# A change to a kernel

A Trainium2 kernel in raw Bass. Each change is traced through the code before it is run; then its result is given, and at the end why.

## The inputs

From the reference program:

~~~python
kernel_name = 'mk_decoder_preln_d2_seqx_r8_e65f01'
~~~

The reference program's inputs, by name, type and shape:

~~~text
x: float32 [16, 128, 128]
ctx_1024: float32 [16, 128, 128]
L0_attn_q_heads: float32 [128, 128]
L0_attn_k_heads: float32 [128, 128]
L0_attn_v_heads: float32 [128, 128]
L0_attn_output_proj: float32 [128, 128]
L0_xattn_Wq: float32 [128, 512]
L0_xattn_Wk: float32 [128, 512]
L0_xattn_Wv: float32 [128, 512]
L0_xattn_Wo: float32 [512, 128]
L0_xattn_bo: float32 [128]
L0_ffn_weight: float32 [128, 128]
L1_attn_Wqkv: float32 [384, 128]
L1_attn_Wout: float32 [128, 128]
L1_xattn_Q: float32 [128, 16, 64]
L1_xattn_K: float32 [128, 16, 64]
L1_xattn_V: float32 [128, 16, 64]
L1_xattn_O: float32 [128, 16, 64]
L1_ffn_gate_w: float32 [128, 8]
L1_ffn_gate_b: float32 [8]
L1_ffn_expert_w: float32 [8, 128, 128]
L1_ffn_expert_b: float32 [8, 128]
~~~

## The kernel

This version passes the check below. Parts that the changes do not touch are left out, as marked.

~~~python
from contextlib import ExitStack
import math
import concourse.bass as bass
from concourse import mybir
F32 = mybir.dt.float32
BF16 = mybir.dt.bfloat16
FP16 = mybir.dt.float16
ALU = mybir.AluOpType
ACT = mybir.ActivationFunctionType
AX_X = mybir.AxisListType.X
P = 128
NSEQ = 16
SH, SD = 16, 8
XD = 64
GH = 4
GN = GH * P
EXPERTS = 8
# ... lines 18 to 22 left out
ROUND = 1.5 * 2.0 ** 23
CLIP = 10.0
SHIFT = 7 * math.log(2.0)
# ... lines 26 to 36 stand in the diff
        def sb(name, shape, dt=F32):
            return ctx.enter_context(nc.sbuf_tensor(f"{name}_{n}", shape, dt))
        def bank(name):
            return ctx.enter_context(nc.psum_tensor(f"{name}_{n}", [P, 512], F32))
        def counter(name, per):
            self.per[name] = per
            return ctx.enter_context(nc.semaphore(f"{name}_{n}"))
        self.n, self.per = n, {}
        self.heads = heads = (8, 16)[n]
        self.chunks = heads // 8
        self.pairs = heads // 2
        self.units_max = SH // GH if n == 0 else 0
        self.cross_units = heads // GH
        units = SH // GH + self.cross_units
        self.x_in = sb("x_in", [P, P])
        self.x1 = sb("x1", [P, P])
        self.x2 = sb("x2", [P, P])
        self.x_out = sb("x_out", [P, P])
        self.c_in = sb("c_in", [P, P])
        self.cT = sb("cT", [P, P])
# ... lines 57 to 60 left out
        self.xn = sb("xn", [P, P])
        self.xnT = sb("xnT", [P, P])
# ... lines 63 to 65 left out
        self.v_self = sb("v_self", [P, SH, 3, SD + 1])
        self.v_cross = sb("v_cross", [P, heads, 3, XD + 1])
        self.k_pad = sb("k_pad", [P, heads, P])
        self.qT = sb("qT", [P, self.pairs, P])
# ... lines 70 to 76 left out
        self.attnT = sb("attnT", [P, self.pairs, P])
        self.S1, self.S2, self.O, self.X = bank("S1"), bank("S2"), bank("O"), bank("X")
        with_max = self.units_max + self.cross_units
        self.loaded = counter("loaded", 2 if n == 0 else 1)
        self.bank_full = counter("bank_full", len(FILLS[n]))
        self.bank_free = counter("bank_free", sum(FILLS[n].values()))
# ... lines 83 to 88 left out
        self.v_parts = counter("v_parts", self.chunks + 1)
        self.s1_full = counter("s1_full", with_max)
        self.max_ready = counter("max_ready", with_max)
        self.max_parts = counter("max_parts", with_max)
        self.s2_full = counter("s2_full", units)
        self.w_ready = counter("w_ready", units)
        self.low_ready = counter("low_ready", units)
# ... lines 96 to 101 stand in the diff
            self.stored = counter("stored", 16)
    def at(self, name, i, n):
        return i * self.per[name] + n
    def filled(self, i, name):
        return self.at("bank_full", i, list(FILLS[self.n]).index(name) + 1)
    def emptied_before(self, i, name):
        return self.at("bank_free", i, sum(list(FILLS[self.n].values())[:list(FILLS[self.n]).index(name)]))
    def emptied(self, i, name):
        return self.emptied_before(i, name) + FILLS[self.n][name]
# ... lines 111 to 115 left out
def decoder(nc, t, out):
    ctx = ExitStack()
    with ctx:
# ... lines 119 to 129 left out
        shift = sb("shift", [P, 1])
# ... lines 131 to 140 left out
        wt = {}
# ... lines 142 to 151 left out
        wt["m_w"] = sb("m_w", [P, EXPERTS, P])
        wt["m_g"] = sb("m_g", [P, EXPERTS])
        wt["m_gb"] = sb("m_gb", [P, EXPERTS])
        wt["m_b"] = sb("m_b", [EXPERTS, P])
        L0, L1 = Layer(nc, ctx, 0), Layer(nc, ctx, 1)
        L0.qk_w, L0.sv_w, L0.so_w, L0.q_w, L0.k_w, L0.v_w, L0.o_w = (
            wt[x] for x in ("a_qk", "a_v", "a_o", "b_q", "b_k", "b_v", "b_o"))
        L1.qk_w, L1.sv_w, L1.so_w, L1.q_w, L1.k_w, L1.v_w, L1.o_w = (
            wt[x] for x in ("d_qk", "d_v", "d_o", "e_q", "e_k", "e_v", "e_o"))
# ... lines 161 to 178 left out
        g_weight = sb("g_weight", [P, EXPERTS])
        g_weightT = sb("g_weightT", [EXPERTS, P])
        mix = sb("mix", [P, 2, P])
# ... lines 182 to 204 left out
        def steps(n):
            for _ in range(n):
                yield
        @block.sync
        def _(sp):
            sp.dma_start(x_all[:, 0, :], t["x"][:, 0, :]).then_inc(in_first, 16)
            sp.dma_start(c_all[:, 0, :], t["ctx"][:, 0, :]).then_inc(in_first, 16)
            for name in FIRST:
                sp.dma_start(wt[name][:], t[name]).then_inc(in_first, 16)
            sp.dma_start(x_all[:, 1:, :], t["x"][:, 1:, :]).then_inc(in_rest, 16)
            sp.dma_start(c_all[:, 1:, :], t["ctx"][:, 1:, :]).then_inc(in_rest, 16)
            for name in REST:
                sp.dma_start(wt[name][:], t[name]).then_inc(in_rest, 16)
            def stack(L, i):
                sp.wait_ge(L.qk_parts, L.at("qk_parts", i, 1))
                for term, parts in enumerate(TERMS):
                    for side in range(2):
                        sp.dma_start(L.stack[SD * term:SD * (term + 1), side, :, :],
                                     L.qk_cut[:, parts[side], side, :]).then_inc(L.stacked, 16)
            def layer0(i):
                yield from steps(2)
                stack(L0, i)
                yield
# ... lines 228 to 234 stand in the diff
            sp.wait_ge(consts, N_CONSTS)
            run(sp, layer0, layer1)
            sp.wait_ge(L1.stored, 16 * NSEQ)
        @block.gpsimd
        def _(pool):
            pool.memset(minus_half[:], -0.5).then_inc(consts, 1)
            pool.memset(shift[:], SHIFT).then_inc(consts, 1)
# ... lines 242 to 250 left out
            pool.drain()
# ... lines 252 to 255 left out
            pool.affine_select(out=mask_qk[:], in_=mask_qk[:], compare_op=ALU.is_ge, fill=MASKED, base=0,
                               pattern=[[0, GH], [-1, P]], channel_multiplier=1).then_inc(consts, 1)
            pool.affine_select(out=mask_kq[:], in_=mask_kq[:], compare_op=ALU.is_ge, fill=MASKED, base=0,
                               pattern=[[0, GH], [1, P]], channel_multiplier=-1).then_inc(consts, 1)
            for L in (L0, L1):
                pool.memset(L.stack[:], 0.0).then_inc(consts, 1)
                pool.memset(L.k_pad[:], 0.0).then_inc(consts, 1)
                pool.memset(L.v_self[:, :, 0, SD:SD + 1], 1.0).then_inc(consts, 1)
                pool.memset(L.v_cross[:, :, 0, XD:XD + 1], 1.0).then_inc(consts, 1)
            def copy(dst, src, one):
                pool.tensor_tensor(dst, src, one, ALU.mult)
            def load_x(i):
                pool.drain()
                if not isinstance(i, int) or i > 0:
                    pool.wait_ge(L0.bank_free, L0.emptied(i - 1, "self_y"))
                copy(tick[:], eps[:], ones[:, 0:1])
                pool.tensor_copy(L0.x_in[:], x_all[:, i, :]).then_inc(L0.loaded, 1)
            def load_c(L, i):
                pool.drain()
                if not isinstance(i, int) or i > 0:
                    pool.wait_ge(L.bank_full, L.filled(i - 1, "ctxT"))
                copy(tick[:], eps[:], ones[:, 0:1])
                pool.tensor_copy(L.c_in[:], c_all[:, i, :]).then_inc(L.loaded, 1)
            def rstd(L, i, k):
                pool.wait_ge(L.stats_ready, L.at("stats_ready", i, k))
                pool.tensor_tensor(L.var_eps[:], L.mean_var[:, 1:2], eps[:], ALU.add)
                pool.drain()
                pool.tensor_tensor(L.rstd[:], L.var_eps[:], minus_half[:], ALU.pow)\
                    .then_inc(L.rstd_ready, 1)
            def cut_qk(L, i):
                pool.wait_ge(L.bank_free, L.emptied(i, "self_qk"))
                copy(L.qk_cut[:, 1, :, :], L.qk_rest[:], ones[:].unsqueeze(1).broadcast_to([P, 2, P]))
                pool.drain()
                pool.tensor_tensor(L.qk_cut[:, 2, :, :], L.qk_rest[:], L.qk_cut[:, 1, :, :],
                                   ALU.subtract).then_inc(L.qk_parts, 1)
            def cut_v(L, i, fill, v, width, h0, h1):
                high = v_halves(v, 3, width)
                pool.wait_ge(L.bank_free, L.emptied(i, fill))
                pool.tensor_tensor(v[:, h0:h1, 1, 0:width], v[:, h0:h1, 0, 0:width],
                                   high[:, h0:h1, 0, 0:width], ALU.subtract)
                pool.drain()
                pool.tensor_tensor(v[:, h0:h1, 2, 0:width], v[:, h0:h1, 1, 0:width],
                                   high[:, h0:h1, 1, 0:width], ALU.subtract).then_inc(L.v_parts, 1)
            def cut_max(L, i, u):
                b = u % 2
                pool.wait_ge(L.max_ready, L.at("max_ready", i, u + 1))
                copy(L.max_cut[:, b, 0, :], L.neg_max[:, b, :], ones[:, 0:GH])
# ... lines 303 to 312 stand in the diff
                    pool.wait_ge(in_rest, N_REST)
                load_x(i)
                load_c(L0, i)
# ... lines 316 to 327 stand in the diff
                yield from units(L0, i, 4, 2)
                yield
                rstd(L0, i, 3)
                yield from steps(3)
            def layer1(i):
                load_c(L1, i)
# ... lines 334 to 352 stand in the diff
        def _(act):
            def take(L, i, fill, dst, src, signal=None):
                act.wait_ge(L.bank_full, L.filled(i, fill))
                act.activation(dst, src, ACT.Copy).then_inc((signal or L.bank_free), 1)
            def self_qk(L, i):
                take(L, i, "self_qk", L.qk_cut[:, 0, :, :],
                     L.X[:, 0:2 * P].rearrange("p (s n) -> p s n", s=2), L.qk_high)
            def even_keys(L, i, c):
                take(L, i, f"cross_k{c}", L.k_pad[0:XD, 8 * c:8 * c + 8:2, :],
                     L.X[0:XD, :].rearrange("p (c n) -> p c n", c=4))
            def values(L, i, fill, v, width, h0, h1):
                take(L, i, fill, v[:, h0:h1, 0, 0:width],
                     L.X[:, 0:(h1 - h0) * width].rearrange("p (h w) -> p h w", w=width))
            def four(L, i, fill, dst, c):
                take(L, i, fill, dst[:, 4 * c:4 * c + 4, :], L.X[:].rearrange("p (c n) -> p c n", c=4))
            def exps(L, i, u, scale, **bias):
# ... lines 369 to 443 stand in the diff
        def _(dve):
            def ternary_weights():
                dve.wait_ge(in_rest, N_REST)
                dve.tensor_reduce(t_abs[:], wt["f_w"][:], AX_X, ALU.add, apply_absolute_value=True)\
# ... lines 448 to 450 left out
                dve.drain()
                dve.reciprocal(t_rec[:], t_scale[:])
                dve.drain()
                dve.tensor_scalar(t_unit[:], wt["f_w"][:], t_rec[:], ROUND, ALU.mult, ALU.add)
                dve.drain()
                dve.tensor_scalar(t_round[:], t_unit[:], -ROUND, 1.0, ALU.add, ALU.min)
                dve.drain()
                dve.tensor_scalar(ternary[:], t_round[:], -1.0, None, ALU.max).then_inc(t_ready, 1)
            def stats(L, i, x):
                dve.bn_stats(L.moments[:], x[:])
                dve.drain()
                dve.bn_aggr(L.mean_var[:], L.moments[:]).then_inc(L.stats_ready, 1)
            def normalise(L, i, k, x):
                dve.wait_ge(L.rstd_ready, L.at("rstd_ready", i, k))
                return dve.tensor_scalar(L.xn[:], x[:], L.mean_var[:, 0:1], L.rstd[:], ALU.subtract, ALU.mult)
            def qk_rest(L, i):
                dve.wait_ge(L.qk_high, L.at("qk_high", i, 1))
                dve.tensor_tensor(L.qk_rest[:], L.X[:, 0:2 * P].rearrange("p (s n) -> p s n", s=2),
                                  L.qk_cut[:, 0, :, :], ALU.subtract).then_inc(L.bank_free, 1)
            def odd_keys(L, i, c):
                dve.wait_ge(L.bank_full, L.filled(i, f"cross_k{c}"))
                dve.tensor_copy(L.k_pad[XD:P, 8 * c + 1:8 * c + 8:2, :],
                                L.X[XD:P, :].rearrange("p (c n) -> p c n", c=4)).then_inc(L.bank_free, 1)
            def row_max(L, i, m):
                dve.wait_ge(L.s1_full, L.at("s1_full", i, m + 1))
                dve.tensor_reduce(L.neg_max[:, m % 2, :], L.S1[:].rearrange("p (h k) -> p h k", h=GH),
                                  AX_X, ALU.max, negate=True).then_inc(L.max_ready, 1)
            def low(L, i, u, clipped=False):
                w = L.w[u % 2]
                dve.wait_ge(L.w_ready, L.at("w_ready", i, u + 1))
                if clipped:
                    w4 = w[:].rearrange("p (h q) -> p h q", h=GH)
                    dve.scalar_tensor_tensor(out=w4, in0=w4, scalar=W_LOW,
                                             in1=w_bound[:].unsqueeze(1).broadcast_to([P, GH, P]),
                                             op0=ALU.max, op1=ALU.min)
                    dve.drain()
                dve.tensor_tensor(L.w_low[u % 2][:], w[:], halves(w[:]), ALU.subtract)\
                    .then_inc(L.low_ready, 1)
            def self_attn(L, i):
                dve.wait_ge(L.pv_done, L.at("pv_done", i, SH // GH))
                dve.tensor_reduce(L.o_sum[:],
                                  L.O[:, 0:SH * 3 * (SD + 1)].rearrange("p (h s w) -> p h w s", s=3, w=SD + 1),
                                  AX_X, ALU.add).then_inc(L.o_free, 1)
                dve.drain()
                dve.reciprocal(L.o_rec[:], L.o_sum[:, :, SD])
                dve.drain()
                dve.tensor_tensor(L.attn[:, 0:P].rearrange("p (h w) -> p h w", w=SD), L.o_sum[:, :, 0:SD],
                                  L.o_rec[:].unsqueeze(2).broadcast_to([P, SH, SD]), ALU.mult)\
                    .then_inc(L.row_ready, 1)
            def cross_attn(L, i, u):
                o = L.O[:, 0:GH * (XD + 1)].rearrange("p (h w) -> p h w", w=XD + 1)
                dve.wait_ge(L.pv_done, L.at("pv_done", i, SH // GH + u + 1))
                dve.reciprocal(L.o_rec[:, 0:GH], o[:, :, XD])
                dve.drain()
                dve.tensor_tensor(L.attn[:, GH * XD * u:GH * XD * (u + 1)].rearrange("p (h w) -> p h w", w=XD),
                                  o[:, :, 0:XD], L.o_rec[:, 0:GH].unsqueeze(2).broadcast_to([P, GH, XD]),
# ... lines 507 to 519 stand in the diff
                dve.tensor_tensor(x[:], L.X[:, 0:P], old[:], ALU.add).then_inc(L.bank_free, 1)
            def quantise(i):
                dve.drain()
                dve.tensor_reduce(a_max[:], L0.xn[:], AX_X, ALU.max, apply_absolute_value=True)
                dve.drain()
                dve.tensor_scalar(a_scale[:], a_max[:], Q_EPS, None, ALU.add)
                dve.drain()
                dve.reciprocal(a_rec[:], a_scale[:])
                dve.tensor_scalar(y_scale[:], a_scale[:], t_scale[:], 1.0 / Q_MAX, ALU.mult, ALU.mult)
                dve.drain()
                dve.tensor_scalar(a_unit[:], L0.xn[:], a_rec[:], Q_MAX, ALU.mult, ALU.mult)
                dve.drain()
                dve.tensor_scalar(a_clip[:], a_unit[:], Q_MAX, -Q_MAX - 1, ALU.min, ALU.max)
                dve.drain()
                dve.tensor_scalar(a_int[:], a_clip[:], ROUND, -ROUND, ALU.add, ALU.add)\
                    .then_inc(L0.row_ready, 1)
            def layer0(i):
                dve.wait_ge(L0.loaded, L0.at("loaded", i, 1))
                stats(L0, i, L0.x_in)
                yield
# ... lines 540 to 555 stand in the diff
                stats(L0, i, L0.x1)
                yield
                normalise(L0, i, 2, L0.x1).then_inc(L0.row_ready, 1)
                yield from steps(2)
                yield from cross_units(L0, i, 4)
# ... lines 561 to 564 left out
                dve.drain()
                dve.tensor_tensor(L0.x2[:], L0.x2[:], wt["b_bias"][:], ALU.add)
                dve.drain()
# ... lines 568 to 572 left out
                dve.wait_ge(L0.bank_full, L0.filled(i, "ffn_y"))
                dve.scalar_tensor_tensor(out=L0.x_out[:], in0=L0.X[:, 0:P], scalar=y_scale[:], in1=L0.x2[:],
                                         op0=ALU.mult, op1=ALU.add).then_inc(L0.bank_free, 1)
                yield
            def gate_logits(i):
                dve.wait_ge(L1.bank_full, L1.filled(i, "gate"))
                dve.tensor_tensor(logits[:], L1.X[:, 0:EXPERTS], wt["m_gb"][:], ALU.add)\
                    .then_inc(L1.bank_free, 1)
                dve.drain()
                dve.tensor_reduce(g_negmax[:], logits[:], AX_X, ALU.max, negate=True)\
                    .then_inc(L1.gate_in, 1)
            def gate_weights(i):
                dve.wait_ge(L1.gate_exp, L1.at("gate_exp", i, 1))
                dve.reciprocal(g_rec[:], g_sum[:])
                dve.drain()
                dve.tensor_scalar(g_soft[:], g_exp[:], g_rec[:], None, ALU.mult)
                dve.drain()
                dve.scalar_tensor_tensor(out=g_kept[:], in0=g_soft[:], scalar=THRESHOLD, in1=g_soft[:],
                                         op0=ALU.is_ge, op1=ALU.mult, accum_out=g_keptsum[:])
                dve.drain()
                dve.scalar_tensor_tensor(out=g_guarded[:], in0=g_keptsum[:], scalar=0.0, in1=g_keptsum[:],
                                         op0=ALU.is_equal, op1=ALU.add)
                dve.drain()
                dve.reciprocal(g_rec2[:], g_guarded[:])
# ... lines 597 to 637 stand in the diff
                yield
                normalise(L1, i, 3, L1.x2).then_inc(L1.row_ready, 1)
                yield
# ... lines 641 to 651 stand in the diff
                    .then_inc(L1.bank_free, 1)
                dve.drain()
# ... lines 654 to 659 left out
        def _(pe):
            def transpose_row(L, i, name, k, src, rows=P, eye=None, dst=None):
                pe.wait_ge(L.bank_free, L.emptied_before(i, name))
                pe.wait_ge(L.row_ready, L.at("row_ready", i, k))
                pe.transpose(L.X[0:rows, 0:P] if dst is None else dst, src, ident[:] if eye is None else eye).then_inc(L.bank_full, 1)
            def context(L, i):
                pe.wait_ge(L.bank_free, L.emptied_before(i, "ctxT"))
                pe.wait_ge(L.loaded, L.at("loaded", i, 2 if L.n == 0 else 1))
                pe.transpose(L.X[:, 0:P], L.c_in[:], ident[:]).then_inc(L.bank_full, 1)
            def self_qk(L, i):
                pe.wait_ge(L.bank_free, L.emptied_before(i, "self_qk"))
                pe.wait_ge(L.bank_free, L.emptied(i, "self_xT"))
                for s in range(2):
                    last = pe.matmul(L.X[:, P * s:P * (s + 1)], L.qk_w[:, s, :], L.xnT[:], start=True, stop=True)
                last.then_inc(L.bank_full, 1)
            def self_v(L, i):
                pe.wait_ge(L.bank_free, L.emptied_before(i, "self_v"))
                pe.matmul(L.X[:, 0:P], L.xnT[:], L.sv_w[:], start=True, stop=True).then_inc(L.bank_full, 1)
            def four_pairs(L, i, name, w, c, xT):
                pe.wait_ge(L.bank_free, L.emptied_before(i, name))
                for k in range(4):
                    col = P * (4 * c + k)
                    last = pe.matmul(L.X[:, P * k:P * (k + 1)], w[:, col:col + P], xT[:], start=True, stop=True)
                last.then_inc(L.bank_full, 1)
            def cross_v(L, i, c):
                pe.wait_ge(L.bank_free, L.emptied_before(i, f"cross_v{c}"))
                pe.matmul(L.X[:], L.cT[:], L.v_w[:, 512 * c:512 * (c + 1)], start=True, stop=True).then_inc(L.bank_full, 1)
            def free_s1(L, i, m):
                pe.wait_ge(L.max_ready, L.at("max_ready", i, m))
            def self_scores1(L, i, u):
                if u == 0:
                    pe.wait_ge(L.stacked, L.at("stacked", i, L.per["stacked"]))
                free_s1(L, i, u)
                pe.matmul(L.S1[:], ident_b[:], mask_qk[:].rearrange("p h k -> p (h k)"), start=True, stop=False)
                for k in range(GH):
                    h = GH * u + k
                    last = pe.matmul(L.S1[:, P * k:P * (k + 1)], L.stack[:, 0, h, :], L.stack[:, 1, h, :],
                                     start=False, stop=k == GH - 1)
                last.then_inc(L.s1_full, 1)
            def take_max(L, k, u, stop):
                for part in range(2):
                    last = pe.matmul(L.S2[:, P * k:P * (k + 1)],
# ... lines 702 to 704 left out
            def self_scores2(L, i, u, masked):
                if u == 0:
                    pe.wait_ge(L.stacked, L.at("stacked", i, L.per["stacked"]))
                pe.wait_ge(L.w_ready, L.at("w_ready", i, u))
                if masked:
                    pe.wait_ge(L.max_parts, L.at("max_parts", i, u + 1))
                    pe.matmul(L.S2[:], ident_b[:], mask_kq[:].rearrange("p h q -> p (h q)"), start=True, stop=False)
                for k in range(GH):
                    h = GH * u + k
                    last = pe.matmul(L.S2[:, P * k:P * (k + 1)], L.stack[:, 1, h, :], L.stack[:, 0, h, :],
                                     start=not masked, stop=not masked)
                    if masked:
                        last = take_max(L, k, u, k == GH - 1)
                last.then_inc(L.s2_full, 1)
            def self_pv(L, i, u):
                W1 = SD + 1
# ... lines 721 to 727 stand in the diff
                    at = 3 * W1 * h
                    pe.matmul(L.O[:, at:at + 3 * W1], halves(L.w[u % 2][:])[:, P * k:P * (k + 1)],
                              high[:, h, :], start=True, stop=False)
                    last = pe.matmul(L.O[:, at:at + 2 * W1], L.w_low[u % 2][:, P * k:P * (k + 1)],
# ... lines 732 to 739 stand in the diff
                    last = pe.matmul(L.S1[:, 2 * P * pair:2 * P * (pair + 1)], L.qT[:, c, :],
                                     L.k_pad[:, 2 * c:2 * c + 2, :].rearrange("p h k -> p (h k)"),
                                     start=True, stop=True)
                last.then_inc(L.s1_full, 1)
            def cross_scores2(L, i, u, m):
                pe.wait_ge(L.w_ready, L.at("w_ready", i, SH // GH + u))
                pe.wait_ge(L.max_parts, L.at("max_parts", i, m + 1))
                for k in range(GH):
                    h = GH * u + k
                    pe.matmul(L.S2[:, P * k:P * (k + 1)], L.k_pad[:, h, :], L.qT[:, h // 2, :],
                              start=True, stop=False)
                    last = take_max(L, k, m, True)
                last.then_inc(L.s2_full, 1)
            def cross_pv(L, i, u):
                W1 = XD + 1
                high = v_halves(L.v_cross, 3, XD)
# ... lines 756 to 761 stand in the diff
                    w = halves(L.w[b][:])[:, P * k:P * (k + 1)]
                    w_low = L.w_low[b][:, P * k:P * (k + 1)]
                    for s in range(3):
                        pe.matmul(o, w, high[:, h, s, :], start=s == 0, stop=False)
# ... lines 766 to 781 stand in the diff
                for k in range(4):
                    col = P * (4 * c + k)
                    last = pe.transpose(L.X[:, P * k:P * (k + 1)], L.attn[:, col:col + P], ident[:])
                last.then_inc(L.bank_full, 1)
            def project(L, i, name, n, w):
                pe.wait_ge(L.bank_free, L.emptied_before(i, name))
                for c in range(n):
# ... lines 789 to 815 stand in the diff
                project(L0, i, "self_y", 1, lambda c: L0.so_w[:])
                yield
                transpose_row(L0, i, "cross_xT", 3, L0.xn[:])
# ... lines 819 to 825 stand in the diff
                transpose_four(L0, i, 0)
                yield
                project(L0, i, "cross_y", 4, lambda c: L0.o_w[:, c, :])
                yield
                transpose_row(L0, i, "ffn_xT", 4, a_int[:], eye=ident_b[:], dst=L0.X[:].bitcast(BF16)[:, 0:P])
                yield
                pe.wait_ge(L0.bank_free, L0.emptied_before(i, "ffn_y"))
                if isinstance(i, int) and i == 0:
                    pe.wait_ge(t_ready, 1)
# ... lines 835 to 859 stand in the diff
                project(L1, i, "self_y", 1, lambda c: L1.so_w[:])
# ... lines 861 to 893 stand in the diff
            pe.wait_ge(const_b, 1)
            run(pe, layer0, layer1)
def kernel(**inputs):
    import numpy as np
    import concourse.bacc as bacc
    from concourse.bass_utils import run_bass_kernel_spmd
# ... lines 900 to 937 left out
~~~

## The check

Each version is built for the chip and then run in the instruction-level simulator with its race detector on. The run must end, and the outputs must be finite and agree with the reference within bounds. A version can fail by a data race, a semaphore race, a deadlock, NaN or inf, wrong values, a read of memory that it has not written, or a refusal by the build. The simulator fills memory that was never written with NaN and refuses most reads of bytes that still belong to an earlier tile.

## Change 1, to the kernel above

~~~diff
--- before.py
+++ after.py
@@ -26,11 +26,11 @@
 W_LOW, W_HIGH = math.exp(SHIFT - CLIP), math.exp(SHIFT + CLIP)
 TERMS = [(0, 0), (0, 1), (1, 0), (1, 1), (0, 2), (2, 0)]
 FILLS = [
-    dict(ctxT=1, self_xT=1, self_qk=1, cross_k0=2, cross_v0=1, self_v=1, self_oT=1, self_y=1,
+    dict(self_xT=1, self_qk=1, self_v=1, ctxT=1, cross_k0=2, cross_v0=1, self_oT=1, self_y=1,
          cross_xT=1, cross_q0=1, cross_oT0=1, cross_y=1, ffn_xT=1, ffn_y=1),
-    dict(ctxT=1, self_xT=1, self_qk=1, cross_k0=2, cross_k1=2, cross_v0=1, cross_v1=1, self_v=1,
+    dict(self_xT=1, self_qk=1, self_v=1, ctxT=1, cross_k0=2, cross_k1=2, cross_v0=1, cross_v1=1,
          self_oT=1, self_y=1, cross_xT=1, cross_q0=1, cross_q1=1, cross_oT0=1, cross_oT1=1, cross_y=1,
-         ffn_xT=1, gate=1, experts0=1, gateT=1, experts1=1, bias=1),
+         ffn_xT=1, gate=1, gateT=1, bias=1),
 ]
 class Layer:
     def __init__(self, nc, ctx, n):
@@ -96,6 +96,7 @@
         self.pv_done = counter("pv_done", units)
         self.o_free = counter("o_free", 1 + self.cross_units)
         if n == 1:
+            self.experts_full = counter("experts_full", 1)
             self.gate_in = counter("gate_in", 1)
             self.gate_exp = counter("gate_exp", 1)
             self.result = counter("result", 1)
@@ -228,7 +229,7 @@
             def layer1(i):
                 yield from steps(2)
                 stack(L1, i)
-                yield from steps(30)
+                yield from steps(25)
                 sp.wait_ge(L1.result, L1.at("result", i, 1))
                 sp.dma_start(out[i], L1.x_out[:]).then_inc(L1.stored, 16)
                 yield
@@ -303,10 +304,10 @@
                 pool.drain()
                 pool.tensor_tensor(L.max_cut[:, b, 1, :], L.neg_max[:, b, :], L.max_cut[:, b, 0, :],
                                    ALU.subtract).then_inc(L.max_parts, 1)
-            def units(L, i, u0, n):
-                for j in range(n + 2):
+            def units(L, i, m0, n):
+                for j in range(n + 3):
                     if j < n:
-                        cut_max(L, i, u0 + j)
+                        cut_max(L, i, m0 + j)
                     yield
             def layer0(i):
                 if isinstance(i, int) and i == 1:
@@ -316,12 +317,15 @@
                 rstd(L0, i, 1)
                 yield from steps(2)
                 cut_qk(L0, i)
-                yield from steps(2)
-                cut_v(L0, i, "cross_v0", L0.v_cross, XD, 0, 8)
                 yield
                 cut_v(L0, i, "self_v", L0.v_self, SD, 0, SH)
-                yield
-                yield from units(L0, i, 0, 4)
+                yield from steps(2)
+                for j in range(7):
+                    if j < 4:
+                        cut_max(L0, i, j)
+                    if j == 2:
+                        cut_v(L0, i, "cross_v0", L0.v_cross, XD, 0, 8)
+                    yield
                 yield
                 rstd(L0, i, 2)
                 yield from steps(3)
@@ -334,19 +338,21 @@
                 rstd(L1, i, 1)
                 yield from steps(2)
                 cut_qk(L1, i)
+                yield
+                cut_v(L1, i, "self_v", L1.v_self, SD, 0, SH)
+                yield from steps(2)
                 yield from steps(3)
                 cut_v(L1, i, "cross_v0", L1.v_cross, XD, 0, 8)
                 yield
                 cut_v(L1, i, "cross_v1", L1.v_cross, XD, 8, 16)
-                yield
-                cut_v(L1, i, "self_v", L1.v_self, SD, 0, SH)
-                yield from steps(1 + 5 + 1)
+                yield from steps(2)
+                yield
                 rstd(L1, i, 2)
-                yield from steps(4)
+                yield from steps(3)
                 yield from units(L1, i, 0, 4)
-                yield from steps(2)
+                yield
                 rstd(L1, i, 3)
-                yield from steps(7)
+                yield from steps(5)
             pool.wait_ge(in_first, N_FIRST)
             run(pool, layer0, layer1)
         @block.scalar
@@ -369,75 +375,80 @@
                 act.wait_ge(L.s2_full, L.at("s2_full", i, u + 1))
                 act.activation(L.w[u % 2][:], L.S2[:], ACT.Exp, scale=scale, **bias)\
                     .then_inc(L.w_ready, 1)
-            def units(L, i, u0, n, scale):
-                for j in range(n + 2):
-                    if 1 <= j <= n:
-                        exps(L, i, u0 + j - 1, scale)
-                    yield
             def layer0(i):
+                yield
+                take(L0, i, "self_xT", L0.xnT[:], L0.X[:, 0:P])
+                yield
+                self_qk(L0, i)
+                yield
+                values(L0, i, "self_v", L0.v_self, SD, 0, SH)
+                yield
                 take(L0, i, "ctxT", L0.cT[:], L0.X[:, 0:P])
                 yield
-                take(L0, i, "self_xT", L0.xnT[:], L0.X[:, 0:P])
-                yield
-                self_qk(L0, i)
-                yield
-                even_keys(L0, i, 0)
-                yield
-                values(L0, i, "cross_v0", L0.v_cross, XD, 0, 8)
-                yield
-                values(L0, i, "self_v", L0.v_self, SD, 0, SH)
-                yield
-                yield from units(L0, i, 0, 4, SD ** -0.5)
+                for j in range(7):
+                    if j == 0:
+                        even_keys(L0, i, 0)
+                    if j == 1:
+                        values(L0, i, "cross_v0", L0.v_cross, XD, 0, 8)
+                    if 1 <= j <= 4:
+                        exps(L0, i, j - 1, SD ** -0.5)
+                    yield
                 take(L0, i, "self_oT", L0.attnT[:, 0, :], L0.X[:, 0:P])
                 yield from steps(2)
                 take(L0, i, "cross_xT", L0.xnT[:], L0.X[:, 0:P])
                 yield
                 four(L0, i, "cross_q0", L0.qT, 0)
                 yield
-                yield from units(L0, i, 4, 2, XD ** -0.5)
+                for j in range(5):
+                    if 1 <= j <= 2:
+                        exps(L0, i, 4 + j - 1, XD ** -0.5)
+                    yield
                 four(L0, i, "cross_oT0", L0.attnT, 0)
                 yield from steps(2)
                 take(L0, i, "ffn_xT", a_intT[:], L0.X[:].bitcast(BF16)[:, 0:P])
                 yield from steps(2)
             def layer1(i):
+                yield
+                take(L1, i, "self_xT", L1.xnT[:], L1.X[:, 0:P])
+                yield
+                self_qk(L1, i)
+                yield
+                values(L1, i, "self_v", L1.v_self, SD, 0, SH)
+                yield
                 take(L1, i, "ctxT", L1.cT[:], L1.X[:, 0:P])
                 yield
-                take(L1, i, "self_xT", L1.xnT[:], L1.X[:, 0:P])
-                yield
-                self_qk(L1, i)
-                yield
-                for c in range(2):
-                    even_keys(L1, i, c)
-                    yield
-                for c in range(2):
-                    values(L1, i, f"cross_v{c}", L1.v_cross, XD, 8 * c, 8 * c + 8)
-                    yield
-                values(L1, i, "self_v", L1.v_self, SD, 0, SH)
-                yield
-                for u in range(4):
-                    exps(L1, i, u, SD ** -0.5, bias=shift[:])
-                    yield
-                yield
+                for j in range(6):
+                    if j < 2:
+                        even_keys(L1, i, j)
+                    if 2 <= j <= 3:
+                        values(L1, i, f"cross_v{j - 2}", L1.v_cross, XD, 8 * (j - 2), 8 * (j - 1))
+                    if j < 4:
+                        exps(L1, i, j, SD ** -0.5, bias=shift[:])
+                    yield
                 take(L1, i, "self_oT", L1.attnT[:, 0, :], L1.X[:, 0:P])
                 yield from steps(2)
                 take(L1, i, "cross_xT", L1.xnT[:], L1.X[:, 0:P])
                 yield
-                for c in range(2):
-                    four(L1, i, f"cross_q{c}", L1.qT, c)
-                    yield
-                yield from units(L1, i, 4, 4, 1.0)
-                for c in range(2):
-                    four(L1, i, f"cross_oT{c}", L1.attnT, c)
-                    yield
-                yield
+                four(L1, i, "cross_q0", L1.qT, 0)
+                yield
+                for j in range(7):
+                    if j == 0:
+                        four(L1, i, "cross_q1", L1.qT, 1)
+                    if 1 <= j <= 4:
+                        exps(L1, i, 4 + j - 1, 1.0)
+                    if j == 5:
+                        four(L1, i, "cross_oT0", L1.attnT, 0)
+                    yield
+                four(L1, i, "cross_oT1", L1.attnT, 1)
+                yield from steps(2)
                 take(L1, i, "ffn_xT", L1.xnT[:], L1.X[:, 0:P])
                 yield
                 act.wait_ge(L1.gate_in, L1.at("gate_in", i, 1))
                 act.activation(g_exp[:], logits[:], ACT.Exp, bias=g_negmax[:], accum_out=g_sum[:])\
                     .then_inc(L1.gate_exp, 1)
-                yield from steps(2)
+                yield
                 take(L1, i, "gateT", g_weightT[:], L1.X[0:EXPERTS, 0:P])
-                yield from steps(3)
+                yield from steps(2)
             act.wait_ge(consts, N_CONSTS)
             run(act, layer0, layer1)
         @block.vector
@@ -507,13 +518,13 @@
                                   ALU.mult).then_inc(L.o_free, 1)
             def cross_units(L, i, m0):
                 n = L.cross_units
-                for j in range(n + 2):
+                for j in range(n + 3):
+                    if 2 <= j <= n + 1:
+                        low(L, i, SH // GH + j - 2)
+                    if j >= 3:
+                        cross_attn(L, i, j - 3)
                     if j < n:
                         row_max(L, i, m0 + j)
-                    if 1 <= j <= n:
-                        low(L, i, SH // GH + j - 1)
-                    if j >= 2:
-                        cross_attn(L, i, j - 2)
                     yield
             def residual(L, i, fill, x, old):
                 dve.wait_ge(L.bank_full, L.filled(i, fill))
@@ -540,16 +551,17 @@
                 normalise(L0, i, 1, L0.x_in).then_inc(L0.row_ready, 1)
                 yield
                 qk_rest(L0, i)
-                yield
-                odd_keys(L0, i, 0)
                 yield from steps(3)
-                for j in range(6):
+                for j in range(7):
+                    if j == 0:
+                        odd_keys(L0, i, 0)
+                    if 2 <= j <= 5:
+                        low(L0, i, j - 2)
                     if j < 4:
                         row_max(L0, i, j)
-                    if 1 <= j <= 4:
-                        low(L0, i, j - 1)
-                    yield
-                self_attn(L0, i)
+                    if j == 6:
+                        self_attn(L0, i)
+                    yield
                 yield
                 residual(L0, i, "self_y", L0.x1, L0.x_in)
                 dve.drain()
@@ -597,41 +609,38 @@
                 dve.drain()
                 dve.tensor_scalar(g_weight[:], g_kept[:], g_rec2[:], None, ALU.mult)\
                     .then_inc(L1.row_ready, 1)
-            def mix_experts(i, half):
-                for k in range(4):
-                    e = 4 * half + k
+            def mix_experts(i):
+                dve.wait_ge(L1.experts_full, L1.at("experts_full", i, 1))
+                for e in range(EXPERTS):
+                    bank, k = (L1.S1, L1.S2)[e // 4], e % 4
+                    dve.scalar_tensor_tensor(
+                        out=mix[:, e % 2, :], in0=bank[:, P * k:P * (k + 1)], scalar=g_weight[:, e:e + 1],
+                        in1=L1.x2[:] if e == 0 else mix[:, (e + 1) % 2, :], op0=ALU.mult, op1=ALU.add)
                     dve.drain()
-                    if k == 0:
-                        dve.wait_ge(L1.bank_full, L1.filled(i, f"experts{half}"))
-                    last = dve.scalar_tensor_tensor(
-                        out=mix[:, e % 2, :], in0=L1.X[:, P * k:P * (k + 1)], scalar=g_weight[:, e:e + 1],
-                        in1=L1.x2[:] if e == 0 else mix[:, (e + 1) % 2, :], op0=ALU.mult, op1=ALU.add)
-                last.then_inc(L1.bank_free, 1)
             def layer1(i):
                 stats(L1, i, L0.x_out)
                 yield
                 normalise(L1, i, 1, L0.x_out).then_inc(L1.row_ready, 1)
                 yield
                 qk_rest(L1, i)
-                yield
-                for c in range(2):
-                    odd_keys(L1, i, c)
-                    yield
                 yield from steps(3)
-                for u in range(4):
-                    low(L1, i, u, clipped=True)
-                    yield
-                yield
-                self_attn(L1, i)
+                for j in range(6):
+                    if j < 2:
+                        odd_keys(L1, i, j)
+                    if 1 <= j <= 4:
+                        low(L1, i, j - 1, clipped=True)
+                    if j == 5:
+                        self_attn(L1, i)
+                    yield
                 yield
                 residual(L1, i, "self_y", L1.x1, L0.x_out)
                 dve.drain()
                 stats(L1, i, L1.x1)
                 yield
                 normalise(L1, i, 2, L1.x1).then_inc(L1.row_ready, 1)
-                yield from steps(3)
+                yield from steps(2)
                 yield from cross_units(L1, i, 0)
-                yield from steps(2)
+                yield
                 residual(L1, i, "cross_y", L1.x2, L1.x1)
                 dve.drain()
                 stats(L1, i, L1.x2)
@@ -641,11 +650,9 @@
                 gate_logits(i)
                 yield
                 gate_weights(i)
-                mix_experts(i, 0)
-                yield from steps(2)
-                mix_experts(i, 1)
-                yield
-                dve.drain()
+                yield
+                dve.drain()
+                mix_experts(i)
                 dve.wait_ge(L1.stored, L1.at("stored", i, 0))
                 dve.wait_ge(L1.bank_full, L1.filled(i, "bias"))
                 dve.tensor_tensor(L1.x_out[:], L1.X[:, 0:P], mix[:, 1, :], ALU.add)\
@@ -721,7 +728,7 @@
                 high = v_halves(L.v_self, 3, SD).rearrange("p h s w -> p h (s w)")
                 pe.wait_ge(L.low_ready, L.at("low_ready", i, u + 1))
                 if u == 0:
-                    pe.wait_ge(L.v_parts, L.at("v_parts", i, L.chunks + 1))
+                    pe.wait_ge(L.v_parts, L.at("v_parts", i, 1))
                     pe.wait_ge(L.o_free, L.at("o_free", i, 0))
                 for k in range(GH):
                     h = GH * u + k
@@ -732,8 +739,8 @@
                                      high[:, h, 0:2 * W1], start=False, stop=True)
                 last.then_inc(L.pv_done, 1)
             def cross_scores1(L, i, u, m):
-                if u == 0:
-                    pe.wait_ge(L.bank_free, L.emptied(i, f"cross_q{L.chunks - 1}"))
+                if u % 2 == 0:
+                    pe.wait_ge(L.bank_free, L.emptied(i, f"cross_q{u // 2}"))
                 free_s1(L, i, m)
                 for pair in range(GH // 2):
                     c = GH // 2 * u + pair
@@ -756,6 +763,8 @@
                 b = (SH // GH + u) % 2
                 pe.wait_ge(L.low_ready, L.at("low_ready", i, SH // GH + u + 1))
                 pe.wait_ge(L.o_free, L.at("o_free", i, 1 + u))
+                if u % 2 == 0:
+                    pe.wait_ge(L.v_parts, L.at("v_parts", i, 2 + u // 2))
                 for k in range(GH):
                     h = GH * u + k
                     o = L.O[:, W1 * k:W1 * (k + 1)]
@@ -766,16 +775,14 @@
                     for s in range(2):
                         last = pe.matmul(o, w_low, high[:, h, s, :], start=False, stop=s == 1)
                 last.then_inc(L.pv_done, 1)
-            def cross_units(L, i, m0):
+            def cross_unit(L, i, j, m0):
                 n = L.cross_units
-                for j in range(n + 2):
-                    if j < n:
-                        cross_scores1(L, i, j, m0 + j)
-                    if 1 <= j <= n:
-                        cross_scores2(L, i, j - 1, m0 + j - 1)
-                    if j >= 2:
-                        cross_pv(L, i, j - 2)
-                    yield
+                if j >= 3:
+                    cross_pv(L, i, j - 3)
+                if j < n:
+                    cross_scores1(L, i, j, m0 + j)
+                if 1 <= j <= n:
+                    cross_scores2(L, i, j - 1, m0 + j - 1)
             def transpose_four(L, i, c):
                 pe.wait_ge(L.bank_free, L.emptied_before(i, f"cross_oT{c}"))
                 pe.wait_ge(L.o_free, L.at("o_free", i, 1 + 2 * (c + 1)))
@@ -789,27 +796,28 @@
                     last = pe.matmul(L.X[:, 0:P], L.attnT[:, c, :], w(c), start=c == 0, stop=c == n - 1)
                 last.then_inc(L.bank_full, 1)
             def layer0(i):
+                yield
+                transpose_row(L0, i, "self_xT", 1, L0.xn[:])
+                yield
+                self_qk(L0, i)
+                yield
+                self_v(L0, i)
+                yield
                 context(L0, i)
-                yield
-                transpose_row(L0, i, "self_xT", 1, L0.xn[:])
-                yield
-                self_qk(L0, i)
-                yield
-                four_pairs(L0, i, "cross_k0", L0.k_w, 0, L0.cT)
-                yield
-                cross_v(L0, i, 0)
-                yield
-                self_v(L0, i)
                 yield
                 if isinstance(i, int) and i == 0:
                     pe.wait_ge(in_rest, N_REST)
-                for j in range(6):
+                for j in range(7):
+                    if j >= 3:
+                        self_pv(L0, i, j - 3)
+                    if j == 0:
+                        four_pairs(L0, i, "cross_k0", L0.k_w, 0, L0.cT)
+                    if j == 1:
+                        cross_v(L0, i, 0)
                     if j < 4:
                         self_scores1(L0, i, j)
                     if 1 <= j <= 4:
                         self_scores2(L0, i, j - 1, True)
-                    if j >= 2:
-                        self_pv(L0, i, j - 2)
                     yield
                 transpose_row(L0, i, "self_oT", 2, L0.attn[:, 0:P])
                 yield
@@ -819,7 +827,9 @@
                 yield
                 four_pairs(L0, i, "cross_q0", L0.q_w, 0, L0.xnT)
                 yield
-                yield from cross_units(L0, i, 4)
+                for j in range(5):
+                    cross_unit(L0, i, j, 4)
+                    yield
                 if isinstance(i, int) and i == 0:
                     pe.wait_ge(t_summed, 1)
                     pe.matmul(L1.X[:, 0:1], ones[:], t_abs[:], start=True, stop=True).then_inc(t_total, 1)
@@ -835,25 +845,24 @@
                 pe.matmul(L0.X[:, 0:P], a_intT[:], ternary[:], start=True, stop=True).then_inc(L0.bank_full, 1)
                 yield
             def layer1(i):
+                yield
+                transpose_row(L1, i, "self_xT", 1, L1.xn[:])
+                yield
+                self_qk(L1, i)
+                yield
+                self_v(L1, i)
+                yield
                 context(L1, i)
                 yield
-                transpose_row(L1, i, "self_xT", 1, L1.xn[:])
-                yield
-                self_qk(L1, i)
-                yield
-                for c in range(2):
-                    four_pairs(L1, i, f"cross_k{c}", L1.k_w, c, L1.cT)
-                    yield
-                for c in range(2):
-                    cross_v(L1, i, c)
-                    yield
-                self_v(L1, i)
-                yield
-                for j in range(5):
+                for j in range(6):
+                    if j >= 2:
+                        self_pv(L1, i, j - 2)
+                    if j < 2:
+                        four_pairs(L1, i, f"cross_k{j}", L1.k_w, j, L1.cT)
+                    if 2 <= j <= 3:
+                        cross_v(L1, i, j - 2)
                     if j < 4:
                         self_scores2(L1, i, j, False)
-                    if j >= 1:
-                        self_pv(L1, i, j - 1)
                     yield
                 transpose_row(L1, i, "self_oT", 2, L1.attn[:, 0:P])
                 yield
@@ -861,33 +870,35 @@
                 yield
                 transpose_row(L1, i, "cross_xT", 3, L1.xn[:])
                 yield
-                for c in range(2):
-                    four_pairs(L1, i, f"cross_q{c}", L1.q_w, c, L1.xnT)
-                    yield
-                yield from cross_units(L1, i, 0)
-                for c in range(2):
-                    transpose_four(L1, i, c)
-                    yield
+                four_pairs(L1, i, "cross_q0", L1.q_w, 0, L1.xnT)
+                yield
+                for j in range(7):
+                    if j == 0:
+                        four_pairs(L1, i, "cross_q1", L1.q_w, 1, L1.xnT)
+                    if j == 5:
+                        transpose_four(L1, i, 0)
+                    cross_unit(L1, i, j, 0)
+                    yield
+                transpose_four(L1, i, 1)
+                yield
                 project(L1, i, "cross_y", 8, lambda c: L1.o_w[:, c, :])
                 yield
                 transpose_row(L1, i, "ffn_xT", 4, L1.xn[:])
                 yield
                 pe.wait_ge(L1.bank_free, L1.emptied_before(i, "gate"))
-                pe.matmul(L1.X[:, 0:EXPERTS], L1.xnT[:], wt["m_g"][:], start=True, stop=True).then_inc(L1.bank_full, 1)
-                yield
-                def experts(half):
-                    pe.wait_ge(L1.bank_free, L1.emptied_before(i, f"experts{half}"))
-                    pe.matmul(L1.X[:], L1.xnT[:],
-                                         wt["m_w"][:, 4 * half:4 * half + 4, :].rearrange("p e d -> p (e d)"),
-                                         start=True, stop=True).then_inc(L1.bank_full, 1)
-                experts(0)
+                pe.matmul(L1.X[:, 0:EXPERTS], L1.xnT[:], wt["m_g"][:], start=True, stop=True)\
+                    .then_inc(L1.bank_full, 1)
+                for half, bank in enumerate((L1.S1, L1.S2)):
+                    last = pe.matmul(bank[:], L1.xnT[:],
+                                     wt["m_w"][:, 4 * half:4 * half + 4, :].rearrange("p e d -> p (e d)"),
+                                     start=True, stop=True)
+                last.then_inc(L1.experts_full, 1)
                 yield
                 transpose_row(L1, i, "gateT", 5, g_weight[:], rows=EXPERTS)
                 yield
-                experts(1)
-                yield
                 pe.wait_ge(L1.bank_free, L1.emptied_before(i, "bias"))
-                pe.matmul(L1.X[:, 0:P], g_weightT[:], wt["m_b"][:], start=True, stop=True).then_inc(L1.bank_full, 1)
+                pe.matmul(L1.X[:, 0:P], g_weightT[:], wt["m_b"][:], start=True, stop=True)\
+                    .then_inc(L1.bank_full, 1)
                 yield
             pe.wait_ge(in_first, N_FIRST)
             pe.wait_ge(consts, N_CONSTS)
~~~

### Trace

1. Hunks in order.
 - FILLS: self_v and ctxT reordered, experts0/experts1 dropped (bank X, `bank_full`, `bank_free`).
 - New semaphore `experts_full`.
 - SP: L1 delay 30 to 25.
 - Pool: `cut_v` and `cut_max` steps moved (`v_parts`, `max_parts`).
 - ACT: evacuations merged into the score loops.
 - DVE: `low`, `row_max`, `cross_attn`, `self_attn` retimed; `mix_experts` reads S1 and S2 instead of X.
 - PE: `self_pv` waits `v_parts` 1; `cross_scores1` waits per q chunk; `cross_pv` waits `v_parts` 2+u//2; PV delayed one trip and issued first; experts go to S1 and S2.

2. Order of fills. PE L0 issues self_xT, self_qk, self_v, ctxT, cross_k0, cross_v0, self_oT and on, matching the dict. PE L1 gives k0, k1, v0, v1, oT, y, xT, q0, q1, oT0, oT1, y, ffn_xT, gate, gateT, bias, which matches too. For L0, `bank_free` runs xT 1 (ACT), qk 2 (DVE), v 3, ctxT 4, k0 6 (ACT and DVE), cross_v0 7. Every refill waits `emptied_before`, so no later increment can stand in for an earlier one, and no wait sits between the two unordered cross_k increments.

3. Step alignment, for deadlock. `run` is left out; aligned step-by-step interleaving is the natural reading of the generators.
 - L0: PE, ACT and Pool each come to 25 yields; the DVE matches as far as printed, with self_attn at step 11, residual 13 and the cross loop at 16–20.
 - L1: PE has the loop at 5–10, oT 11, y 12, xT 13, q0 14, cross 15–21, oT1 22, y 23, ffn_xT 24, gate 25, gateT 26, bias 27.
 - DVE L1: self_attn 10, residual 12, cross 15–21, residual 23, logits 25, weights 26, mix 27.
 - Pool L1: cross_v0 cut at 8, cross_v1 at 9, rstd 2 at 12, cut_max from 15, rstd 3 at 23. SP waits `result` at step 27.
 No engine waits on a later step of another.

4. L0 self loop by hand.
 - j=0: PE four_pairs k0, scores1(0); ACT even_keys; DVE odd_keys, row_max(0); Pool cut_max(0).
 - j=1: PE cross_v needs `bank_free` 6, met at j=0; scores1(1) needs max_ready 1; scores2(0) needs max_parts 1; ACT values then exps(0).
 - j=3: PE self_pv(0) needs low_ready 1 from DVE at j=2, then scores1(3), scores2(2).
 - j=6: PE self_pv(3) needs low(3) from DVE j=5; DVE self_attn waits pv_done 4. Every wait is met in the same or an earlier trip.

5. Does delaying PV let `exps` overwrite w while PE still reads it? exps(u) writes w[u%2] after s2_full u+1. scores2(u) is issued at j=u+1, and `self_pv(L0, i, j - 3)` puts pv(u-2) first in that same trip. The Trainium skill states that matmuls start and complete in program order, so s2_full implies that pv(u-2) has finished, and that PV had itself waited for low(u-2). w_low[u%2] is protected through w_ready by the same chain. In L1, scores2(u) and pv(u-2) share trip j=u, PV first.

6. neg_max and max_cut. row_max(m) rewrites neg_max[m%2] after s1_full m+1; PE issued scores2(m-2) one trip before scores1(m), and that waited max_parts m-1, so cut_max(m-2) is over. cut_max(m) rewrites max_cut only after max_ready m+1, hence after scores1(m), behind scores2(m-2)'s reads.

7. v_parts. Is the weaker count enough? Pool increments in order self_v, cross_v0, cross_v1, on one semaphore, with a drain inside each cut. self_pv waits `at("v_parts", i, 1)`: the self cut. cross_pv at u=0 waits 2; L1 u=2 waits 3, L0 has no u=2. Heads 0–7 belong to chunk 0, units 0 and 1, so u//2 fits. For the next iteration ACT overwrites v_self only after bank_full of self_v, behind the older PVs on PE.

8. Moved cross operands. cT is written by ACT before `four_pairs` can pass emptied ctxT. k_pad is complete when cross_scores1 sees emptied cross_q0, whose total includes all k fills. qT: unit u uses pairs 2u and 2u+1, so units 0 and 1 need chunk 0 and units 2 and 3 chunk 1, as `cross_q{u // 2}` waits. L1.xnT is read by q1 at trip 0 and replaced only at ffn_xT, later on PE.

9. L1 cross loop.
 - j=3: PE pv(0), scores1(3), scores2(2); DVE low(1), cross_attn(0), row_max(3). pv(0) needs low(0) from DVE j=2.
 - j=4: pv(1) needs o_free 2, from cross_attn(0) at j=3.
 - j=5: `transpose_four(L1, i, 0)` needs o_free 3, from cross_attn(1) at DVE j=4; its columns 0–511 are units 0 and 1 exactly, while later units write 512 and up.
 - j=6: pv(3), cross_attn(3). o_rec reuse is ordered by o_free, then PE, then pv_done.

10. Experts in S1 and S2: are the banks free when written? S1's last reader is row_max(3); scores2(3) waited max_parts 4, which follows it. S2's last reader is exps of unit 7; cross_pv(3) waited the last low_ready, after w_ready. Both precede the expert matmuls on PE. xnT is ready because the gate waits emptied ffn_xT. Each matmul is 512 fp32, one bank, `start=True`.

11. Next iteration: self_scores2 rewrites S2 with a w_ready wait at i*8 that says nothing of `mix_experts`. What orders it? The first PE act of L1 at i+1 is `transpose_row` self_xT, waiting emptied_before(i+1), all of iteration i, whose last increment is the bias add on DVE. A drain after every mix instruction precedes that add. The old experts fills' bank_free increments are thus not missed.

12. mix_experts values: e=0 takes x2 and writes mix 0, e=1 reads mix 0, and e=7 leaves mix[1], read by the final add. g_weight is drained first. in0 is the sole PSUM operand, in1 is SBUF: legal on the VectorE. `experts_full` rises once per token after the second matmul, waited at i+1.

13. load_c waits `filled(i - 1, "ctxT")`, now the fourth fill; c_in's transpose has ended by then. The sv_w use at step 3 precedes the in_rest wait, as does its printed former position; the FIRST list is left out.

14. Forecast: no fault found. The riskiest new access is the S1/S2 reuse by experts, closed forward by the `bank_free` wait in `transpose_row` for self_xT and backward by the low_ready wait in `cross_pv`. The version should end with the same values.

Verdict before the run: it passes the check (chance of passing: 87 in 100).

### Result

The version passed the check.

## Why change 1 passed

A near version deadlocked:

~~~text
DeadlockException: Deadlock detected!
simulate(): machine quiescent with 20 timeline(s) still parked — deadlock:
  core 0 I-1107: parked on SemWait { wait: SyncWait { sync_type: semaphore, id: 110, ant_name: Some("s1_full_0"), wait_mode: sem_ge_imm, wait_value: Some(10), wait_reg: None }, receive_overhead_ns: 7 }
  core 0 I-117: parked on SemWait { wait: SyncWait { sync_type: semaphore, id: 139, ant_name: Some("result_1"), wait_mode: sem_ge_imm, wait_value: Some(1), wait_reg: None }, receive_overhead_ns: 0 }
[cut]
~~~

From that version to this one:

~~~diff
--- before.py
+++ after.py
@@ -230,5 +230,5 @@
                 yield from steps(2)
                 stack(L1, i)
-                yield from steps(26)
+                yield from steps(25)
                 sp.wait_ge(L1.result, L1.at("result", i, 1))
                 sp.dma_start(out[i], L1.x_out[:]).then_inc(L1.stored, 16)
@@ -729,5 +729,5 @@
                 pe.wait_ge(L.low_ready, L.at("low_ready", i, u + 1))
                 if u == 0:
-                    pe.wait_ge(L.v_parts, L.at("v_parts", i, L.chunks + 1))
+                    pe.wait_ge(L.v_parts, L.at("v_parts", i, 1))
                     pe.wait_ge(L.o_free, L.at("o_free", i, 0))
                 for k in range(GH):
@@ -764,4 +764,6 @@
                 pe.wait_ge(L.low_ready, L.at("low_ready", i, SH // GH + u + 1))
                 pe.wait_ge(L.o_free, L.at("o_free", i, 1 + u))
+                if u % 2 == 0:
+                    pe.wait_ge(L.v_parts, L.at("v_parts", i, 2 + u // 2))
                 for k in range(GH):
                     h = GH * u + k
~~~

The riskiest place is layer 1's self loop on PE. At j=2 the code issues `self_pv(L1, i, j - 2)` before `cross_v(L1, i, j - 2)`, and `cross_v` for chunk 1 only comes at j=3. `self_pv` at u=0 waits `L.at("v_parts", i, 1)`, the Pool's self_v cut, which depends on neither. The cross cuts are awaited in `cross_pv` by `2 + u // 2`: 2 at u=0, 3 at u=2.

The near version waited for `L.chunks + 1` in `self_pv`, which is 3 in layer 1. Counts 2 and 3 need `cross_v` matmuls standing behind that wait in PE's own stream: a certain cycle. In layer 0 the same count is 2, reached at Pool's j=2, before PE's j=3.

The message fits. `s1_full_0` at 10 is 6 + 4, layer 0's `row_max` m=3 for token 1, whose scores PE would issue one step later; `result_1` at 1 is token 0 unfinished. The PE instruction itself is not in the printed part, and `run` is left out, so the pair is likely, not named. In the kernel before the change, `L.chunks + 1` was safe because every `cross_v` and `self_v` preceded the self loop.

The rule comes from the code: a queue cannot meet a wait whose increment depends on its own later instruction.

On a chip. No chip run of this version is shown, and a pass in the simulator leaves that open.

The trace in hindsight. The forecast was right. Step 7 decided it, by matching each `v_parts` wait to its cut. It showed that count 1 is enough but not that it is needed: the trace ran layer 0's self loop by hand in step 4, and never layer 1's, where `self_pv` stands before `cross_v`. Step 3 covers that loop only by its step numbers; these recount correctly (Pool's cross cuts at 8 and 9, PE's first layer 1 `self_pv` at 7). Step 3 rests on the left-out `run`, and step 13 on the left-out FIRST list. The pass settles, for the simulator, the doubts about step alignment and about experts in S1 and S2.

To carry over. When producers are moved into the consumer's loop on one engine, check for each trip that every semaphore count awaited needs nothing issued later on that same engine, separately for each layer whose counts differ.
